# A change to a kernel

A Trainium2 kernel in raw Bass. Each change is traced through the code before it is run; then its result is given, and at the end why.

## The inputs

From the reference program:

~~~python
kernel_name = 'mk_decoder_preln_d1_seqx_r4_06ee3f'
~~~

The reference program's inputs, by name, type and shape:

~~~text
x: float32 [2, 1024, 256]
ctx_1024: float32 [2, 77, 256]
mask_BxS2_ik0: int32 [2, 77]
L0_attn_W_in: float32 [256, 4096]
L0_attn_b_in: float32 [4096]
L0_attn_W_out: float32 [1024, 256]
L0_attn_b_out: float32 [256]
L0_xattn_Wq: float32 [256, 256]
L0_xattn_bq: float32 [256]
L0_xattn_Wk: float32 [256, 256]
L0_xattn_bk: float32 [256]
L0_xattn_Wv: float32 [256, 256]
L0_xattn_bv: float32 [256]
L0_xattn_Wo: float32 [256, 256]
L0_xattn_bo: float32 [256]
L0_ffn_gate_w: float32 [8, 256]
L0_ffn_rms_w: float32 [256]
L0_ffn_W1: float32 [8, 704, 256]
L0_ffn_W2: float32 [8, 704, 256]
L0_ffn_W3: float32 [8, 256, 704]
~~~

## The kernel

This version passes the check below. Parts that the changes do not touch are left out, as marked.

~~~python
from contextlib import ExitStack
import concourse.bass as bass
from concourse import mybir
ALU = mybir.AluOpType
ACT = mybir.ActivationFunctionType
AX = mybir.AxisListType
F32 = mybir.dt.float32
F32R = mybir.dt.float32r
BF16 = mybir.dt.bfloat16
U32 = mybir.dt.uint32
P = 128
B, T, D = 2, 1024, 256
H, DH = 16, 64
DC = D // P
NT = B * T // P
SB = T // P
HALF = T // 2
PAIRS = B * H // 2
QP = H // 2
NB = 2 * SB
NA = (SB - 2)
ROOTS = ((0, 2), (2, 4), (4, 6), (6, 7), (7, 8))
LOGS = ((0, 1), (1, 2), (2, 4), (4, 6), (6, 8))
def parts_until(parts, block):
    return next(i + 1 for i, (_, end) in enumerate(parts) if block < end)
EPS_D, EPS_LN, EPS_RMS = 1e-4, 1e-5, 1e-6
XH, XD = 16, D // 16
KC = 77
HPB = 4
HPC = XH // DC
LOGITS = ((0, 0, 0, 6), (1, 0, 6, 2), (1, 2, 8, 4), (2, 0, 12, 4))
LBANKS = ((0, 0, 6), (1, 6, 6), (2, 12, 4))
E, DE = 8, 704
NC = -(-DE // P)
DEH = DE // 2
ET = 2 * NT + E
NEG = -1e9
C_ID, C_SQ, C_ONES, C_SK, C_ROWS, C_LO, C_HM, C_IOTA, C_UNIT, C_W = 0, 128, 256, 320, 322, 323, 324, 332, 340, 341
R_TRI, R_ONES, R_POS, R_TILE, R_STEP, R_EXCL, R_SIGN, R_TOK = 0, P, 2 * P, 3 * P, 3 * P + ET, 3 * P + ET + NT, 3 * P + ET + NT + 9 * E, 3 * P + ET + NT + 10 * E
R_LANE = R_TOK + NT
R_PAD = R_LANE + 1
R_W = R_PAD + 1
# ... lines 43 to 70 left out
def program(nc, x, ctx_t, mask, w_in, b_in, w_out, w_x, b_cols, rows_in, gate_w, w1, w2, w3, consts, r_consts, out):
    with ExitStack() as ctx:
        def sb(name, shape, dt=F32):
            return ctx.enter_context(nc.sbuf_tensor(name, shape, dt))
        def psum(name, shape, dt=F32):
            return ctx.enter_context(nc.psum_tensor(name, shape, dt))
        def sem(name):
            return ctx.enter_context(nc.semaphore(name))
        ps_s = psum("ps_s", [P, 2, T])
        ps_o = psum("ps_o", [P, T])
        ps_p = psum("ps_p", [P, T])
        h_t = nc.dram_tensor("h_t", [PAIRS, P, T], F32, kind="Internal").ap()
        y_rows = nc.dram_tensor("y_rows", [NT * P + P, D], F32, kind="Internal").ap()
        acc = nc.dram_tensor("acc", [NT * P + P, D], F32, kind="Internal").ap()
# ... lines 85 to 101 left out
        q_hi = sb("q_hi", [P, T], F32R)
        k_hi = sb("k_hi", [P, T], F32R)
# ... lines 104 to 115 left out
        q32, k32, q_sq, v_t = qk, norms, qk_sq, qk_sq
# ... lines 117 to 159 left out
        def take(n):
            room_at[0] += n
            return room[:, room_at[0] - n:room_at[0]]
# ... lines 163 to 224 left out
        S_ = type("Sems", (), s)
        ident = cst[:, C_ID:C_ID + P]
        C_IN, CST_IN = 16 * (DC + 4 + 1 + 4 + 1 + 1), 16 * (1 + 8)
# ... lines 228 to 230 left out
        def _(sp):
            sp.dma_start(x_first[0], x[0].rearrange("(n p) d -> p n d", p=P)).then_inc(S_.x_in, 16)
            sp.dma_start(cst[:], consts).then_inc(S_.cst_in, 16)
            def load_weights(p, q, kind, raw, landed, split):
                if not (isinstance(p, int) and p == 0):
                    sp.wait_ge(S_.x_in, 16)
                    sp.wait_ge(split, 2 * p)
                src = w_in.rearrange("(c p) (q h k n) -> p c q h k n", p=P, h=2, k=2, n=P)
                for c in range(DC):
                    sp.dma_start(raw[:, c], src[:, c, bass.ds(q, 1), :, kind, :].rearrange(
                        "p q h n -> p (q h) n")).then_inc(landed, 16)
            def load_qk(p, q):
                load_weights(p, q, 0, raw_qk, S_.qk_in, S_.wqk_ok)
            def load_vg(p, q):
                load_weights(p, q, 1, raw_vg, S_.vg_in, S_.wvg_ok)
            def store_pair(p):
                sp.wait_ge(S_.x_in, 16)
                sp.wait_ge(S_.h_ok, p + 1)
                sp.dma_start(h_t[bass.ds(p, 1)].rearrange("a p t -> p (a t)"), o_raw[:]).then_inc(S_.h_out, 16)
# ... lines 250 to 288 left out
            for p in range(PAIRS - 4, PAIRS - 1):
                store_pair(p)
            sp.wait_ge(S_.av_blk, SB * (PAIRS - 1) + 4)
            sp.wait_ge(S_.add_ok, NA * (PAIRS - 1) + 2)
            sp.wait_ge(S_.addb_ok, NA * (PAIRS - 1) + 2)
            sp.dma_start(x_sb, x.rearrange("b (n p) d -> p (b n) d", p=P)).then_inc(S_.x2_in, 16)
            sp.wait_ge(S_.av_blk, SB * PAIRS)
            sp.wait_ge(S_.add_ok, NA * PAIRS)
            sp.wait_ge(S_.addb_ok, NA * PAIRS)
            sp.dma_start(rc, r_consts).then_inc(S_.rc_in, 16)
            sp.dma_start(w_o, w_out.rearrange("(q p) n -> p q n", p=P)).then_inc(S_.wo_in, 16)
            def load_tile(i):
                src = h_t.rearrange("(b q) p t -> b p q t", b=B)[bass.ds((i >> 3) & 1, 1), :, :, bass.ds((i & 7) * P, P)]
                sp.dma_start(h_tile, src.rearrange("b p q t -> p (b q) t")).then_inc(S_.ht_in, 16)
            def store_rows(i):
                sp.wait_ge(S_.x_in, 16)
                sp.wait_ge(S_.y_ok, i + 1)
                sp.dma_start(y_rows[bass.ds(i * P, P)], y_n).then_inc(S_.yr_out, 16)
                sp.wait_ge(S_.base_ok, i + 1)
                base_rows = x_sb[:, bass.ds(i, 1), :].rearrange("p a d -> p (a d)")
                sp.dma_start(acc[bass.ds(i * P, P)], base_rows).then_inc(S_.ab_out, 16)
            def load_expert(e, slot):
                for k, w in enumerate((w1, w2)):
                    sp.dma_start(w12[:, slot, k], w[bass.ds(e, 1)].rearrange("e (c p) n -> p (e c) n", p=P)).then_inc(S_.e_in, 16)
                sp.dma_start(w3_sb[:, slot, 0:NC - 1], w3[bass.ds(e, 1), 0:(NC - 1) * P].rearrange(
                    "e (n p) d -> p (e n) d", p=P)).then_inc(S_.e_in, 16)
                sp.dma_start(w3_sb[0:DE - (NC - 1) * P, slot, NC - 1], w3[bass.ds(e, 1), (NC - 1) * P:DE].rearrange(
                    "e p d -> p (e d)")).then_inc(S_.e_in, 16)
# ... lines 317 to 350 left out
        def _(pe):
# ... lines 352 to 378 left out
            def project_step(out, hi, lo, p, k, i):
                th, n, c = i // (3 * DC), i // DC % 3, i % DC
                w, xn_part = ((hi, xn_hi), (lo, xn_hi), (hi, xn_lo))[n]
                tok = ((p >> 3) & 1) * T + th * HALF
                return pe.matmul(out[:, th * HALF:(th + 1) * HALF], w[:, c, k, :], xn_part[:, c, bass.ds(tok, HALF)],
                                 start=n == c == 0, stop=n == 2 and c == DC - 1)
            STEPS = 2 * 3 * DC
            def project_qk(p, i0, i1, rows_before):
                for i in range(i0, i1):
# ... lines 388 to 393 left out
                    if i == STEPS:
                        pe.wait_ge(S_.q_ok, p + 1)
                    mm = project_step(ps_p, wqk_hi, wqk_lo, p, i // STEPS, i % STEPS)
                    if i == STEPS - 1:
# ... lines 398 to 400 left out
            def project_first():
                pe.wait_ge(S_.wqk_ok, 2)
                for k, out in enumerate((ps_p, ps_s[:, 1])):
                    for i in range(STEPS):
                        if k == 0 and i % (STEPS // 2) == 0:
                            pe.wait_ge(S_.xnt_ok, 2 + 2 * (i // (STEPS // 2)))
                        mm = project_step(out, wqk_hi, wqk_lo, 0, k, i)
                    mm.then_inc((S_.q_proj, S_.k_proj)[k], 1)
            def norm_q(n):
                pe.wait_ge(S_.sqq_ok, n + 1)
                if not (isinstance(n, int) and n == 0):
                    pe.wait_ge(S_.max_ok, NB * n - 1)
                for th in range(2):
                    t = slice(th * HALF, (th + 1) * HALF)
                    mm = pe.matmul(ps_s[:, 0, t], cst[:, C_SQ:C_SQ + P], q_sq[:, t], start=True, stop=True)
                mm.then_inc(S_.norm_mm, 1)
            def norm_k(n, out):
                pe.wait_ge(S_.sqk_ok, n + 1)
                if not (isinstance(n, int) and n == 0):
                    pe.wait_ge(S_.qn_ok, n + 1)
                for b in range(SB):
                    mm = pe.matmul(out[:, 2 * b:2 * b + 2], k_sq[:, b * P:(b + 1) * P], cst[:, C_SK:C_SK + 2], start=True, stop=True)
                mm.then_inc(S_.k2_mm, 1)
            def project_v(n, keys):
                pe.wait_ge(S_.wvg_ok, 2 * n + 2)
                if keys is not None:
                    pe.wait_ge(S_.k_cp, keys)
                else:
                    pe.wait_ge(S_.q_ok, 1)
                for i in range(STEPS):
                    mm = project_step(ps_p, wvg_hi, wvg_lo, n, 0, i)
                mm.then_inc(S_.v_proj, 1)
            def project_g(n, out, keys=None):
                if keys is not None:
                    pe.wait_ge(S_.k_cp, keys)
                else:
                    pe.wait_ge(S_.max_ok, NB * n + NB)
                for i in range(STEPS):
                    mm = project_step(out, wvg_hi, wvg_lo, n, 1, i)
                mm.then_inc(S_.g_proj, 1)
            def turn_v(n):
                pe.wait_ge(S_.vt_ok, n + 1)
                if isinstance(n, int) and n == 0:
                    pe.wait_ge(S_.k2_ok, 1)
                else:
                    pe.wait_ge(S_.oraw_ok, n)
                for b in range(SB):
                    mm = pe.transpose(ps_o[:, b * P:(b + 1) * P], v_t[:, b * P:(b + 1) * P], ident)
                mm.then_inc(S_.v_turned, 1)
            def distances(n, b):
# ... lines 451 to 462 left out
                for th in range(2):
                    if fill and b:
                        pe.wait_ge((S_.fill_ok, S_.max_ok)[th], (b, 2 * b)[th])
                    t = slice(th * HALF, (th + 1) * HALF)
                    terms = ((k_hi[:, s_blk], q_hi), (k_hi[:, s_blk], q_lo), (k_lo[:, s_blk], q_hi), (k_n[:], q_n))
                    for i, (k, q) in enumerate(terms):
                        for h in range(2):
# ... lines 470 to 473 left out
                if not fill:
                    mm.then_inc(S_.s_ready, 1)
            def values(n, b):
                if b == 0:
                    pe.wait_ge(S_.v_ok, n + 1)
                if b in [start for start, _ in LOGS]:
                    pe.wait_ge(S_.w_ok, len(LOGS) * n + parts_until(LOGS, b))
                for th in range(2):
                    t = slice(th * HALF, (th + 1) * HALF)
                    for h in range(2):
                        r = slice(h * DH, (h + 1) * DH)
                        mm = pe.matmul(ps_o[r, t], v_pair[:, b, r], wts[:, h, b, t], start=b == 0, stop=b == SB - 1)
                mm.then_inc(S_.av_blk, 1)
            def row_sums(n, turned):
                pe.wait_ge(S_.add_ok, NA * (n + 1))
                pe.wait_ge(S_.addb_ok, NA * (n + 1))
                if turned:
                    pe.wait_ge(S_.vt_ok, n + 2)
                else:
                    pe.wait_ge(S_.rln_ok, n)
                for th in range(2):
                    t = slice(th * HALF, (th + 1) * HALF)
                    for h in range(2):
                        mm = pe.matmul(ps_p[h * DH:(h + 1) * DH, t], cst[:, C_ONES:C_ONES + DH], acc_w[:, h, t], start=True, stop=True)
                mm.then_inc(S_.sum_mm, 1)
            def pair(p, first=False, ahead=2):
                if ahead == 0:
                    context()
                for b in range(SB):
                    values(p, b)
                    if ahead == 2 and b >= 2:
                        project_qk(p + 2, 4 * (b - 2), 4 * (b - 1), None if first else p)
                    if ahead >= 1:
                        distances(p + 1, b)
                if ahead >= 1:
                    if ahead == 1:
                        pe.wait_ge(S_.rln_ok, p)
                    project_v(p + 1, p + 3 if ahead == 2 else PAIRS)
                    if ahead == 2:
                        norm_q(p + 2)
                    project_g(p + 1, ps_s[:, 1])
                    turn_v(p + 1)
                row_sums(p, ahead >= 1)
                if ahead == 2:
                    norm_k(p + 2, ps_s[:, 0])
            pe.wait_ge(S_.cst_in, CST_IN)
# ... lines 520 to 524 left out
            norm_k(0, ps_o)
            for b in range(SB):
                distances(0, b)
                if b == 0:
# ... lines 529 to 539 left out
            norm_k(1, ps_s[:, 0])
            pair(0, first=True)
            with pe.Fori(1, PAIRS - 2) as p:
                pair(p)
            pair(PAIRS - 2, ahead=1)
            pair(PAIRS - 1, ahead=0)
            bank_a, bank_b, bank_x = ps_o[:, 0:512], ps_o[:, 512:1024], ps_s[:, 1, 512:1024]
            def attn_out(i, part, n):
                if part == 0:
                    if n == 0:
                        pe.wait_ge(S_.oraw_ok, PAIRS)
                        pe.wait_ge(S_.wo_in, 16)
                    else:
                        pe.wait_ge(S_.x1_ok, i)
                    pe.wait_ge(S_.ht_in, 16 * (i + 1))
                for q in range(part * H // 4, (part + 1) * H // 4):
                    mm = pe.matmul(bank_a[:, 0:D], h_tile[:, q, :], w_o[:, q, :], start=q == 0, stop=q == H // 2 - 1)
                if part:
                    mm.then_inc(S_.y_mm, 1)
            def turn_x(i, n):
                pe.wait_ge(S_.xn2_ok, i + 1)
                if 1 <= n <= 2:
                    pe.wait_ge(S_.qt_ok, i)
                if n >= 3:
                    pe.wait_ge(S_.gl_ok, i - 2)
                for c in range(DC):
                    mm = pe.transpose(bank_b[:, c * P:(c + 1) * P], xn2[:, c * P:(c + 1) * P], ident)
                mm.then_inc(S_.xt_mm, 1)
            def query(i):
                pe.wait_ge(S_.xnt2_ok, i + 1)
                for c in range(DC):
                    for cc in range(DC):
                        mm = pe.matmul(bank_b[:, c * P:(c + 1) * P], w_x_sb[:, 0, cc, c * P:(c + 1) * P], xn2_t[:, cc, :],
                                       start=cc == 0, stop=cc == DC - 1)
                mm.then_inc(S_.q_mm, 1)
            def logits(i, n):
# ... lines 576 to 581 left out
                for bank, at, h, heads in LOGITS:
                    c, h0 = h // HPC, h % HPC
                    rhs = k_blk[:, bass.ds(((i >> 3) & 1) * DC + c, 1), h0:h0 + heads, :].rearrange("p a h k -> p (a h k)")
                    at = (bank % 2) * HALF + at * KC
                    mm = pe.matmul(ps_s[:, bank // 2, at:at + heads * KC], q_t[:, c, :], rhs, start=True, stop=True)
                mm.then_inc(S_.lg_mm, 1)
            def turn_p(i, k, n):
                if k == 0:
                    pe.wait_ge(S_.exp_ok, i + 1)
                    if n == 0:
                        pe.wait_ge(S_.rln_ok, PAIRS)
                if n >= 1 or k >= 2:
                    pe.wait_ge((S_.pta_ok, S_.ptd_ok)[k % 2], 2 * i + k // 2)
                for j in range(HPB):
                    mm = pe.transpose(ps_p[0:KC, (k % 2) * HALF + j * P:(k % 2) * HALF + (j + 1) * P], lg[:, HPB * k + j, :], ident)
                mm.then_inc(S_.pt_mm, 1)
            def x_values(i, n):
                if n >= 1:
                    pe.wait_ge(S_.x2_ok, i)
                pe.wait_ge(S_.pta_ok, 2 * i + 2)
                pe.wait_ge(S_.ptd_ok, 2 * i + 2)
                for h in range(XH):
                    mm = pe.matmul(bank_x[:, h * (XD + 1):(h + 1) * (XD + 1)], p_t[:, h, :],
                                   v_x[:, bass.ds((i >> 3) & 1, 1), h, :], start=True, stop=True)
                mm.then_inc(S_.avx_mm, 1)
            def turn_o(i):
                pe.wait_ge(S_.o_ok, i + 1)
                for c in range(DC):
                    mm = pe.transpose(bank_x[:, c * P:(c + 1) * P], o_x.rearrange("p h d -> p (h d)")[:, c * P:(c + 1) * P], ident)
                mm.then_inc(S_.ot_mm, 1)
            def x_out(i):
                pe.wait_ge(S_.ot_ok, i + 1)
                for c in range(DC):
                    mm = pe.matmul(bank_x[:, 0:D], o_t[:, c, :], w_x_sb[:, 3, c, :], start=c == 0, stop=c == DC - 1)
                mm.then_inc(S_.out_mm, 1)
            def turn_y(i, queries):
                pe.wait_ge(S_.y_ok, i + 1)
                if queries:
                    pe.wait_ge(S_.qt_ok, i + 3)
                for c in range(DC):
                    mm = pe.transpose(bank_b[:, c * P:(c + 1) * P], y_n[:, c * P:(c + 1) * P], ident)
                mm.then_inc(S_.yt_mm, 1)
            def gates(i):
                pe.wait_ge(S_.yt_ok, i + 1)
                for c in range(DC):
                    mm = pe.matmul(bank_b[:, 0:E], y_tile[:, c, :], gate_sb[:, c, :], start=c == 0, stop=c == DC - 1)
                mm.then_inc(S_.gl_mm, 1)
            def step(t, n, s1=True, s2=True, s3=True, s4=True):
                if s3:
                    turn_p(t - 2, 0, n - 2)
# ... lines 632 to 654 left out
            for t in range(4):
                step(t, t, s2=t >= 1, s3=t >= 2, s4=t >= 3)
            with pe.Fori(4, NT) as t:
                step(t, 4)
            for t in range(NT, NT + 3):
                step(t, 4, s1=False, s2=t <= NT, s3=t <= NT + 1)
            pe.wait_ge(S_.rc_in, 16)
            pe.wait_ge(S_.a_ok, 1)
            pe.wait_ge(S_.l_ok, NT)
            rank = ps_s[:, 0, 0:(NT + 1) * E]
            a_flat = a17.rearrange("p n e -> p (n e)")
            pe.matmul(rank, sums[:, 0:P], a_flat, start=True, stop=True)
            for j in range(1, NT + 1):
                mm = pe.matmul(rank[:, j * E:], sums[:, P:2 * P], a_flat[:, 0:(NT + 1 - j) * E], start=False,
                               stop=True, skip_group_check=True)
            mm.then_inc(S_.rank_mm, 1)
            pe.wait_ge(S_.oh2_ok, 1)
# ... lines 672 to 675 left out
            def turn_in(i, par, k):
                pe.wait_ge((S_.yg_even, S_.yg_odd)[par], 16 * (k + 1))
                if not (isinstance(i, int) and i == 0):
                    pe.wait_ge(S_.ytt_ok, i)
                for c in range(DC):
                    mm = pe.transpose(ps_o[:, c * P:(c + 1) * P], y_in[:, par, c * P:(c + 1) * P], ident)
                mm.then_inc(S_.yt2_mm, 1)
            def up_gate(i, par, j, slot, lead):
                if not lead:
                    pe.wait_ge(S_.hm_ok, 2 * i + j - 1)
                for k in range(2):
                    for c in range(DC):
                        mm = pe.matmul(ps_s[:, k, j * HALF:j * HALF + DEH], y_tt[:, par, c],
                                       w12[:, bass.ds(slot, 1), k, c, j * DEH:(j + 1) * DEH], start=c == 0, stop=c == DC - 1)
                mm.then_inc(S_.ug_mm, 1)
# ... lines 691 to 703 left out
            def down(i, par, slot, lead):
                pe.wait_ge(S_.hta_ok, i + 1)
                pe.wait_ge(S_.htd_ok, i + 1)
                if not lead:
                    pe.wait_ge(S_.o_ok2, i)
                for n in range(NC):
                    m = min(P, DE - n * P)
                    mm = pe.matmul(ps_o[:, HALF:HALF + D], h_tt[0:m, par, n], w3_sb[0:m, bass.ds(slot, 1), n],
                                   start=n == 0, stop=n == NC - 1)
                mm.then_inc(S_.w3_mm, 1)
            def slot_of(i):
                return pe.value_load(tab_i[0:1, bass.ds(ET + i, 1)], min_val=0, max_val=1)
            def expert_tile(i, par, k, n, last=False):
                slot = slot_of(i)
                count = pe.value_load(tab_i[0:1, bass.ds(i, 1)], min_val=64, max_val=64 * E)
# ... lines 719 to 742 left out
            mm.then_inc(S_.wslot_mm, 1)
            with pe.Fori(1, pairs - 1) as k:
                expert_tile(2 * k, 0, k, 2)
                expert_tile(2 * k + 1, 1, k, 2)
            expert_tile(2 * pairs - 2, 0, pairs - 1, 2)
            expert_tile(2 * pairs - 1, 1, pairs - 1, 2, last=True)
            turn_h(2 * pairs - 1, 1, False)
            down(2 * pairs - 1, 1, slot_of(2 * pairs - 1), False)
        @block.vector
        def _(dve):
# ... lines 753 to 758 left out
            def row_stats(b):
                dve.wait_ge((S_.x_in, S_.xb_in)[b], 16)
                for i in range(SB):
                    bn = dve.bn_stats(stats[:, b * SB + i, :], x_first[b][:, i, :])
                bn.then_inc(S_.stats_ok, 1)
            def row_aggr(b):
                dve.wait_ge(S_.stats_ok, b + 1)
                for i in range(b * SB, (b + 1) * SB):
                    bn = dve.bn_aggr(mean_var[:, i, :], stats[:, i, :])
                bn.then_inc(S_.aggr_ok, 1)
            def row_rstd(b):
                dve.wait_ge(S_.std_ok, b + 1)
                dve.reciprocal(rstd[:, b * SB:(b + 1) * SB], std[:, b * SB:(b + 1) * SB]).then_inc(S_.rstd_ok, 1)
            def turned_low(k):
                n, c = k // DC, k % DC
                src = ps_s[:, k // 2, (k % 2) * HALF:(k % 2 + 1) * HALF] if n < 2 else ps_o[:, (k % 2) * HALF:(k % 2 + 1) * HALF]
                dve.wait_ge(S_.xh_ok, k + 1)
                dve.tensor_tensor(xn_lo[:, c, n * HALF:(n + 1) * HALF], src, xn_hi[:, c, n * HALF:(n + 1) * HALF].bitcast(F32),
                                  ALU.subtract).then_inc(S_.xnt_ok, 1)
# ... lines 778 to 780 left out
            dve.wait_ge(S_.rstd_ok, 1)
            for i in range(SB):
                bn = dve.tensor_scalar(xn[0][:, i, :], x_first[0][:, i, :], mean_var[:, i, 0:1], rstd[:, i:i + 1],
                                       ALU.subtract, ALU.mult)
# ... lines 785 to 794 left out
            def bias(k, p):
                return b_pair[:, k, bass.ds(p & (QP - 1), 1)]
            def copy_q(n):
                dve.wait_ge(S_.q_proj, n + 1)
                if not (isinstance(n, int) and n == 0):
                    dve.wait_ge(S_.sqq_ok, n)
                dve.tensor_scalar(q32[:], ps_p[:], bias(0, n), -2.0, ALU.add, ALU.mult).then_inc(S_.q_ok, 1)
            def copy_k(n):
                dve.wait_ge(S_.k_proj, n + 1)
                if not (isinstance(n, int) and n == 0):
                    dve.wait_ge(S_.sqk_ok, n)
                dve.tensor_scalar(k32[:], ps_s[:, 1] if isinstance(n, int) and n == 0 else ps_p[:], bias(1, n), None, ALU.add).then_inc(S_.k_cp, 1)
            def split_high(n):
                dve.wait_ge(S_.q_ok, n + 1)
                dve.wait_ge(S_.k_cp, n + 1)
                dve.tensor_copy(q_hi[:], q32[:])
                dve.tensor_copy(k_hi[:], k32[:]).then_inc(S_.hi_ok, 1)
            def split_low(n):
                dve.wait_ge(S_.hi_ok, n + 1)
                dve.tensor_tensor(q_lo[:], q32[:], q_hi[:].bitcast(F32), ALU.subtract)
                dve.tensor_tensor(k_lo[:], k32[:], k_hi[:].bitcast(F32), ALU.subtract).then_inc(S_.split_ok, 1)
            def norm_rows(n):
                dve.wait_ge(S_.norm_mm, n + 1)
                dve.tensor_copy(q_n[:], ps_s[:, 0]).then_inc(S_.qn1, 1)
                dve.wait_ge(S_.qn1, n + 1)
                dve.scalar_tensor_tensor(out=q_n[:], in0=q_n[:].bitcast(F32), scalar=cst[:, C_LO:C_LO + 1], in1=ps_s[:, 0],
                                         op0=ALU.mult, op1=ALU.add).then_inc(S_.qn_ok, 1)
            def copy_k2(n):
                dve.wait_ge(S_.k2_mm, n + 1)
                dve.tensor_copy(k2[:], ps_o[:, 0:NB] if isinstance(n, int) and n == 0 else ps_s[:, 0, 0:NB]).then_inc(S_.k2_ok, 1)
            def copy_vt(n, normed):
                dve.wait_ge(S_.v_proj, n + 1)
                dve.wait_ge(S_.norm_mm, normed)
                dve.tensor_scalar(v_t[:], ps_p[:], bias(2, n), None, ALU.add).then_inc(S_.vt_ok, 1)
            def copy_g(n):
                dve.wait_ge(S_.g_proj, n + 1)
                g = vg[:, bass.ds(n & 1, 1)].rearrange("p a t -> p (a t)")
                dve.tensor_scalar(g, ps_p[:] if isinstance(n, int) and n == 0 else ps_s[:, 1], bias(3, n), None, ALU.add).then_inc(S_.g_ok, 1)
            def copy_v(n):
                dve.wait_ge(S_.v_turned, n + 1)
                dve.tensor_copy(v_pair.rearrange("p b d -> p (b d)"), ps_o[:]).then_inc(S_.v_ok, 1)
            def copy_values(n):
                dve.wait_ge(S_.av_blk, SB * (n + 1))
                if not (isinstance(n, int) and n == 0):
                    dve.wait_ge(S_.h_out, 16 * n)
                dve.tensor_copy(o_raw[:], ps_o[:]).then_inc(S_.oraw_ok, 1)
            def add_first(n):
                dve.wait_ge(S_.w_ok, len(LOGS) * n + parts_until(LOGS, 1))
                if not (isinstance(n, int) and n == 0):
                    dve.wait_ge(S_.sum_mm, n)
                for h in range(2):
                    dve.tensor_tensor(acc_w[:, h], wts[:, h, 0], wts[:, h, 1], ALU.add).then_inc(S_.add0_ok, 1)
            def add_second(n, b):
                dve.wait_ge(S_.w_ok, len(LOGS) * n + parts_until(LOGS, b))
                if b == 2:
                    dve.wait_ge(S_.add0_ok, 2 * n + 2)
                else:
                    dve.wait_ge(S_.addb_ok, NA * n + b - 2)
                dve.tensor_tensor(acc_w[:, 1], acc_w[:, 1], wts[:, 1, b], ALU.add).then_inc(S_.addb_ok, 1)
            def guard(n, b, free):
                if not (isinstance(n, int) and n == 0) and b <= 1:
                    dve.wait_ge(S_.add0_ok, 2 * n)
                if free is not None:
                    dve.wait_ge(S_.addb_ok, free)
                dve.wait_ge(S_.s_ready, SB * (n - 1) + b + 1)
                if free is not None:
                    dve.wait_ge(S_.add_ok, free)
                for h in range(2):
                    dve.tensor_scalar(wts[:, h, b, :], ps_s[:, h, :], k2[:, 2 * b + h:2 * b + h + 1], 0.0,
                                      ALU.add, ALU.max).then_inc(S_.max_ok, 1)
            def guard_halves(b):
                for th in range(2):
                    t = slice(th * HALF, (th + 1) * HALF)
                    dve.wait_ge(S_.fill_s, 2 * b + th + 1)
                    for h in range(2):
                        g = dve.tensor_scalar(wts[:, h, b, t], ps_s[:, h, t], k2[:, 2 * b + h:2 * b + h + 1], 0.0, ALU.add, ALU.max)
                        if th:
                            g.then_inc(S_.max_ok, 1)
                        elif h:
                            g.then_inc(S_.fill_ok, 1)
            def gate(n):
                dve.wait_ge(S_.gr_ok, n + 1)
                dve.wait_ge(S_.oraw_ok, n + 1)
                g = vg[:, bass.ds(n & 1, 1)].rearrange("p a t -> p (a t)")
                dve.tensor_tensor(o_raw[:], o_raw[:], g, ALU.mult).then_inc(S_.h_ok, 1)
            def context():
                dve.wait_ge(S_.c_in, C_IN)
                dve.tensor_scalar(mask_f[:].rearrange("p b k -> p (b k)"), mask_i[:], NEG, None, ALU.mult)
                dve.wait_ge(S_.kv_mm, 1)
                for b in range(B):
                    for c in range(DC):
                        kk = dve.tensor_scalar(k_raw[:, b * DC + c], ps_s[:, 0, (b * DC + c) * KC:(b * DC + c + 1) * KC],
                                               b_qk_x[:, DC + c:DC + c + 1], None, ALU.add)
                kk.then_inc(S_.k_ok, 1)
                dve.wait_ge(S_.k_ok, 1)
                for bc in range(B * DC):
                    dve.tensor_tensor(k_blk[:, bc], k_raw[:, bc].unsqueeze(1).broadcast_to([P, HPC, KC]),
                                      cst[:, C_HM:C_HM + HPC].unsqueeze(2).broadcast_to([P, HPC, KC]), ALU.mult)
                for b in range(B):
                    vv = dve.tensor_tensor(v_x[:, b, :, 0:XD], ps_s[0:KC, 0, HALF + b * D:HALF + (b + 1) * D].rearrange("p (h d) -> p h d", d=XD),
                                           brow[0:KC, 1].rearrange("p (h d) -> p h d", d=XD), ALU.add)
                vv.then_inc(S_.kv_ok, 1)
            def pair(p, first=False, ahead=2):
                if ahead >= 1:
                    dve.wait_ge(S_.k2_ok, p + 2)
                add_first(p)
                if ahead == 0:
                    context()
                for b in range(SB):
                    if b == 6 and not first:
                        gate(p - 1)
                    if b == 4 and ahead == 2:
                        copy_q(p + 2)
                    if b == 7 and ahead == 2:
                        copy_k(p + 2)
                    if b >= 2:
                        add_second(p, b)
                    if ahead >= 1:
                        guard(p + 1, b, NA * p + (b - 1) if b >= 2 else None)
                copy_values(p)
                if ahead == 2:
                    split_high(p + 2)
                if ahead >= 1:
                    copy_vt(p + 1, p + 3 if ahead == 2 else PAIRS)
                if ahead == 2:
                    norm_rows(p + 2)
                if ahead >= 1:
                    copy_g(p + 1)
                    copy_v(p + 1)
                if ahead == 2:
                    split_low(p + 2)
                    copy_k2(p + 2)
            row_stats(1)
            copy_q(0)
            row_aggr(1)
            copy_k(0)
            row_rstd(1)
            split_low(0)
            norm_rows(0)
            copy_k2(0)
            copy_vt(0, 1)
            for b in range(SB):
                if b == 4:
                    dve.wait_ge(S_.zero_out, 32)
                guard_halves(b)
                if b == 0:
                    copy_v(0)
                if b == 3:
                    copy_q(1)
                    turned_low(4)
                    turned_low(5)
                if b == 4:
                    turned_low(6)
                    turned_low(7)
            copy_k(1)
            split_high(1)
            norm_rows(1)
            copy_g(0)
            split_low(1)
            copy_k2(1)
            pair(0, first=True)
            with dve.Fori(1, PAIRS - 2) as p:
                pair(p)
            pair(PAIRS - 2, ahead=1)
            pair(PAIRS - 1, ahead=0)
            dve.wait_ge(S_.x2_in, 16)
            dve.tensor_tensor(x_sb, x_sb, brow[:, 0:1].broadcast_to([P, NT, D]), ALU.add).then_inc(S_.xb_ok, 1)
            bank_a, bank_b, bank_x = ps_o[:, 0:512], ps_o[:, 512:1024], ps_s[:, 1, 512:1024]
            def xt(i):
                return x_sb[:, bass.ds(i, 1), :].rearrange("p a d -> p (a d)")
# ... lines 965 to 978 left out
            def norm_x(i, n):
                dve.wait_ge(S_.r1_ok, i + 1)
                dve.wait_ge(S_.mv_ok, i + 1)
                if n >= 1:
                    dve.wait_ge(S_.xt_mm, i)
                dve.tensor_scalar(xn2, x1s, mv2[:, 0, 0:1], r2[:, 0:1], ALU.subtract, ALU.mult).then_inc(S_.xn2_ok, 1)
            def copy_xt(i):
                dve.wait_ge(S_.xt_mm, i + 1)
                dve.tensor_copy(xn2_t.rearrange("p c t -> p (c t)"), bank_b[:, 0:D]).then_inc(S_.xnt2_ok, 1)
            def copy_xq(i):
                dve.wait_ge(S_.q_mm, i + 1)
                for c in range(DC):
                    q = dve.tensor_scalar(q_t[:, c], bank_b[:, c * P:(c + 1) * P], b_qk_x[:, c:c + 1], XD ** -0.5, ALU.add, ALU.mult)
                q.then_inc(S_.qt_ok, 1)
# ... lines 993 to 1007 left out
            def probs_t(i, k, n):
                dve.wait_ge(S_.pt_mm, 4 * i + k + 1)
                if n >= 1:
                    dve.wait_ge(S_.avx_mm, i)
                dve.tensor_copy(p_t[:, HPB * k:HPB * (k + 1), :].rearrange("p h t -> p (h t)"),
                                ps_p[0:KC, HALF:2 * HALF]).then_inc(S_.ptd_ok, 1)
            def divide(i):
                dve.wait_ge(S_.avx_mm, i + 1)
                av = bank_x[:, 0:XH * (XD + 1)].rearrange("p (h d) -> p h d", d=XD + 1)
                dve.reciprocal(den[:], av[:, :, XD]).then_inc(S_.den_ok, 1)
                dve.wait_ge(S_.den_ok, i + 1)
                dve.tensor_tensor(o_x, av[:, :, 0:XD], den[:].unsqueeze(2).broadcast_to([P, XH, XD]), ALU.mult).then_inc(S_.o_ok, 1)
            def copy_o(i):
                dve.wait_ge(S_.ot_mm, i + 1)
                dve.tensor_copy(o_t.rearrange("p c t -> p (c t)"), bank_x[:, 0:D]).then_inc(S_.ot_ok, 1)
            def residual2(i, n):
                dve.wait_ge(S_.out_mm, i + 1)
                if n >= 1:
                    dve.wait_ge(S_.base_ok, i)
                dve.wait_ge(S_.x1b_ok, i + 1)
                dve.tensor_tensor(x2s, xt(i), bank_x[:, 0:D], ALU.add).then_inc(S_.x2_ok, 1)
                dve.wait_ge(S_.x2_ok, i + 1)
                dve.bn_stats(st2[:, 1, :], x2s).then_inc(S_.st2_ok, 1)
            def moments2(i):
                dve.wait_ge(S_.xb_ok, 1)
                dve.wait_ge(S_.st2_ok, i + 1)
                dve.bn_aggr(mv2[:, 1, :], st2[:, 1, :]).then_inc(S_.mv2_ok, 1)
            def norm_x2(i, n):
                dve.wait_ge(S_.r2_ok, i + 1)
                if n >= 1:
                    dve.wait_ge(S_.base_ok, i)
                dve.tensor_scalar(xin, x2s, mv2[:, 1, 0:1], r2[:, 1:2], ALU.subtract, ALU.mult).then_inc(S_.xin_ok, 1)
            def expert_in(i, n):
                dve.wait_ge(S_.r3_ok, i + 1)
                if n >= 1:
                    dve.wait_ge(S_.yr_out, 16 * i)
                dve.scalar_tensor_tensor(out=y_n, in0=xin, scalar=r2[:, 2:3], in1=brow[:, 3], op0=ALU.mult,
                                         op1=ALU.mult).then_inc(S_.y_ok, 1)
            def copy_y(i):
                dve.wait_ge(S_.yt_mm, i + 1)
                dve.tensor_copy(y_tile.rearrange("p c t -> p (c t)"), bank_b[:, 0:D]).then_inc(S_.yt_ok, 1)
            def copy_gates(i):
                dve.wait_ge(S_.gl_mm, i + 1)
                dve.tensor_copy(gl[:, bass.ds(i, 1), :].rearrange("p a e -> p (a e)"), bank_b[:, 0:E]).then_inc(S_.gl_ok, 1)
            def step(t, n, s1=True, s2=True, s3=True, s4=True):
                if s3:
                    probs_t(t - 2, 1, n - 2)
# ... lines 1055 to 1082 left out
            for t in range(4):
                step(t, t, s2=t >= 1, s3=t >= 2, s4=t >= 3)
                if t == 0:
                    gate(PAIRS - 1)
                    dve.wait_ge(S_.h_ok, PAIRS)
            with dve.Fori(4, NT) as t:
                step(t, 4)
            for t in range(NT, NT + 3):
                step(t, 4, s1=False, s2=t <= NT, s3=t <= NT + 1)
            dve.wait_ge(S_.gl_ok, NT)
            for i in range(NT):
# ... lines 1094 to 1204 left out
            def read_slot_weights():
                part = ps_o[:, 256:256 + 3 * ET].rearrange("p (j e) -> p j e", j=3)
                dve.wait_ge(S_.wslot_mm, 1)
                dve.tensor_copy(w_slot[:], part[:, 0]).then_inc(S_.wslot_ok, 1)
                for j in (1, 2):
                    dve.wait_ge(S_.wslot_ok, j)
                    dve.tensor_tensor(w_slot[:], w_slot[:], part[:, j], ALU.add).then_inc(S_.wslot_ok, 1)
            def copy_in(i, par, n):
                dve.wait_ge(S_.yt2_mm, i + 1)
                if n >= 2:
                    dve.wait_ge(S_.ug_mm, 2 * i - 2)
                dve.tensor_copy(y_tt[:, par].rearrange("p c t -> p (c t)"), ps_o[:, 0:D]).then_inc(S_.ytt_ok, 1)
            def gated(i, par, j, n):
                dve.wait_ge(S_.silu_ok, 2 * i + j + 1)
                if j == 0 and n >= 2:
                    dve.wait_ge(S_.th_b, i - 1)
                t = slice(j * DEH, (j + 1) * DEH)
                dve.tensor_tensor(h_sb[:, par, t], s_up[:, t], ps_s[:, 1, j * HALF:j * HALF + DEH], ALU.mult).then_inc(S_.hm_ok, 1)
            def copy_h(i, par, n):
                dve.wait_ge(S_.th_b, i + 1)
                if n >= 2:
                    dve.wait_ge(S_.w3_mm, i - 1)
                m = DE - (NC - 1) * P
                dve.tensor_copy(h_tt[:, par, 4], ps_p[:, 4 * P:5 * P])
                dve.tensor_copy(h_tt[0:m, par, 5], ps_p[0:m, 5 * P:6 * P]).then_inc(S_.htd_ok, 1)
            def expert_tile(i, par, n, last=False):
                gated(i, par, 0, n)
                if n >= 1:
                    copy_h(i - 1, 1 - par, n - 1)
                gated(i, par, 1, n)
                if not last:
                    copy_in(i + 1, 1 - par, n + 1)
            weigh_slots(0)
            copy_in(0, 0, 0)
            expert_tile(0, 0, 0)
            weigh_slots(1)
            expert_tile(1, 1, 1)
            read_slot_weights()
            expert_tile(2, 0, 2)
            expert_tile(3, 1, 3)
            dve.wait_ge(S_.tab_ok, 1)
            pairs = dve.value_load(pairs_i[0:1, 0:1], min_val=NT - 2, max_val=ET // 2 - 2) + 2
            with dve.Fori(2, pairs - 1) as k:
                expert_tile(2 * k, 0, 3)
                expert_tile(2 * k + 1, 1, 3)
            expert_tile(2 * pairs - 2, 0, 3)
            expert_tile(2 * pairs - 1, 1, 3, last=True)
            copy_h(2 * pairs - 1, 1, 3)
        @block.scalar
        def _(act):
            act.wait_ge(S_.eps_ok, 1)
            def row_std(b):
                act.wait_ge(S_.aggr_ok, b + 1)
                act.activation(std[:, b * SB:(b + 1) * SB], mean_var[:, b * SB:(b + 1) * SB, 1], ACT.Sqrt,
                               bias=eps_ln[:, 0:1]).then_inc(S_.std_ok, 1)
            def turned_high(k):
                n, c = k // DC, k % DC
                src = ps_s[:, k // 2, (k % 2) * HALF:(k % 2 + 1) * HALF] if n < 2 else ps_o[:, (k % 2) * HALF:(k % 2 + 1) * HALF]
                act.wait_ge(S_.tr_ok, k + 1)
                act.activation(xn_hi[:, c, n * HALF:(n + 1) * HALF], src, ACT.Copy).then_inc(S_.xh_ok, 1)
            act.preload_act_table_set("sqrt_and_others")
            row_std(0)
            for k in range(4):
                turned_high(k)
            act.wait_ge(S_.q_ok, 1)
            act.activation(q_hi[:], q32[:], ACT.Copy)
            row_std(1)
            act.wait_ge(S_.k_cp, 1)
            act.activation(k_hi[:], k32[:], ACT.Copy).then_inc(S_.hi_ok, 1)
            def chunk(start, end):
                return wts[:, :, start:end, :].rearrange("p h b t -> p h (b t)")
            def rows(n):
                act.wait_ge(S_.sum_mm, n + 1)
                if not (isinstance(n, int) and n == 0):
                    act.wait_ge(S_.gr_ok, n)
                act.activation(rinv[:], ps_p[:], ACT.Ln, bias=eps_d[:, 0:1]).then_inc(S_.rln_ok, 1)
                act.wait_ge(S_.rln_ok, n + 1)
                act.activation(rinv[:], rinv[:], ACT.Exp, scale=-1.0).then_inc(S_.r_ok, 1)
            def roots(n):
                for start, end in ROOTS:
                    if isinstance(n, int) and start in (2, 4):
                        turned_high(start + 2)
                        turned_high(start + 3)
                    act.wait_ge(S_.max_ok, NB * n + 2 * end)
                    act.activation(chunk(start, end), chunk(start, end), ACT.Sqrt).then_inc(S_.sqrt_ok, 1)
            def weights(n, first):
                act.preload_act_table_set("natural_log_exp_and_others")
                for c, (start, end) in enumerate(LOGS):
                    act.wait_ge(S_.sqrt_ok, len(ROOTS) * n + parts_until(ROOTS, end - 1))
                    act.activation(chunk(start, end), chunk(start, end), ACT.Ln, bias=eps_d[:, 0:1]).then_inc(S_.ln_ok, 1)
                    act.wait_ge(S_.ln_ok, len(LOGS) * n + c + 1)
                    act.activation(chunk(start, end), chunk(start, end), ACT.Exp, scale=-2.0).then_inc(S_.w_ok, 1)
                    if c == 2 and not first:
                        rows(n - 1)
            roots(0)
            weights(0, True)
            with act.Fori(1, PAIRS) as p:
                roots(p)
                weights(p, False)
            rows(PAIRS - 1)
            def probs_t(i, k, n):
                act.wait_ge(S_.pt_mm, 4 * i + k + 1)
                if n >= 1:
                    act.wait_ge(S_.avx_mm, i)
                act.activation(p_t[:, HPB * k:HPB * (k + 1), :].rearrange("p h t -> p (h t)"), ps_p[0:KC, 0:HALF],
                               ACT.Copy).then_inc(S_.pta_ok, 1)
            def rstd_of(i, src, dst, scale, eps, logged, ready):
                act.activation(dst, src, ACT.Ln, bias=eps[:, 0:1], scale=scale).then_inc(logged, 1)
                act.wait_ge(logged, i + 1)
                act.activation(dst, dst, ACT.Exp, scale=-0.5).then_inc(ready, 1)
            def step(t, n, s1=True, s2=True, s3=True, s4=True):
                if s3:
                    probs_t(t - 2, 0, n - 2)
                if s4:
                    i = t - 3
                    act.wait_ge(S_.mv2_ok, i + 1)
                    if n >= 4:
                        act.wait_ge(S_.xin_ok, i)
                    rstd_of(i, mv2[:, 1, 1:2], r2[:, 1:2], 1.0, eps_ln, S_.lr2, S_.r2_ok)
                if s3:
                    probs_t(t - 2, 2, n - 2)
                if s4:
                    act.wait_ge(S_.xin_ok, i + 1)
                    if n >= 4:
                        act.wait_ge(S_.y_ok, i)
                    act.activation(sq_junk, xin, ACT.Square, accum_out=r2[:, 3:4]).then_inc(S_.ms_ok, 1)
                    act.wait_ge(S_.ms_ok, i + 1)
                    rstd_of(i, r2[:, 3:4], r2[:, 2:3], 1.0 / D, eps_rms, S_.lr3, S_.r3_ok)
                if s2:
                    act.wait_ge(S_.sub_ok, t)
                    act.activation(lg, lg, ACT.Exp).then_inc(S_.exp_ok, 1)
                if s1:
                    act.wait_ge(S_.mv_ok, t + 1)
                    if n >= 1:
                        act.wait_ge(S_.xn2_ok, t)
                    rstd_of(t, mv2[:, 0, 1:2], r2[:, 0:1], 1.0, eps_ln, S_.lr1, S_.r1_ok)
            for t in range(4):
                step(t, t, s2=t >= 1, s3=t >= 2, s4=t >= 3)
            with act.Fori(4, NT) as t:
                step(t, 4)
            for t in range(NT, NT + 3):
                step(t, 4, s1=False, s2=t <= NT, s3=t <= NT + 1)
            act.wait_ge(S_.dlt_ok, 1)
            act.activation(pw[:, 1], pw[:, 0], ACT.Exp).then_inc(S_.pe_ok, 1)
            def silu(i, j, n):
                act.wait_ge(S_.ug_mm, 2 * i + j + 1)
                if n >= 1:
                    act.wait_ge(S_.hm_ok, 2 * i + j - 1)
                act.activation(s_up[:, j * DEH:(j + 1) * DEH], ps_s[:, 0, j * HALF:j * HALF + DEH],
                               ACT.Silu).then_inc(S_.silu_ok, 1)
            def copy_h(i, par, n):
                act.wait_ge(S_.th_a, i + 1)
                if n >= 2:
                    act.wait_ge(S_.w3_mm, i - 1)
                act.activation(h_tt[:, par, 0:4].rearrange("p n t -> p (n t)"), ps_p[:, 0:4 * P], ACT.Copy).then_inc(S_.hta_ok, 1)
            def copy_out(i, par, k, n):
                act.wait_ge(S_.w3_mm, i + 1)
                if n >= 2:
                    act.wait_ge((S_.os_even, S_.os_odd)[par], 16 * k)
                act.wait_ge(S_.wslot_ok, 3)
                act.activation(o_sb[:, par], ps_o[:, HALF:HALF + D], ACT.Copy, scale=w_slot[:, bass.ds(i, 1)]).then_inc(S_.o_ok2, 1)
            def expert_tile(i, par, k, n):
                silu(i, 0, n)
                if n >= 1:
                    copy_h(i - 1, 1 - par, n - 1)
                silu(i, 1, n)
                if n >= 1:
                    copy_out(i - 1, 1 - par, k if par else k - 1, n - 1)
# ... lines 1373 to 1377 left out
            pairs = act.value_load(pairs_i[0:1, 0:1], min_val=NT - 2, max_val=ET // 2 - 2) + 2
            with act.Fori(2, pairs) as k:
                expert_tile(2 * k, 0, k, 3)
                expert_tile(2 * k + 1, 1, k, 3)
# ... lines 1382 to 1384 left out
        def _(pool):
            unit = cst[:, C_UNIT:C_UNIT + 1].broadcast_to([P, T])
            def split_w(n, raw, hi, lo, landed, done, projected, width):
                pool.wait_ge(landed, 16 * DC * (n + 1))
                if not (isinstance(n, int) and n == 0):
                    pool.wait_ge(projected, n)
                out_hi, out_lo = (w[:].rearrange("p c k (h d) -> p c h k d", d=DH) for w in (hi, lo))
# ... lines 1392 to 1400 left out
            def split_qk(n):
                split_w(n, raw_qk, wqk_hi, wqk_lo, S_.qk_in, S_.wqk_ok, S_.k_proj, 0)
            def split_vg(n):
                split_w(n, raw_vg, wvg_hi, wvg_lo, S_.vg_in, S_.wvg_ok, S_.g_proj, 0)
            def square_q(n, turned):
                pool.wait_ge(S_.q_ok, n + 1)
                if turned is not None:
                    pool.wait_ge(S_.v_turned, turned)
                pool.tensor_tensor(q_sq[:], q32[:], q32[:], ALU.mult).then_inc(S_.sqq_ok, 1)
            def square_k(n):
                pool.wait_ge(S_.k_cp, n + 1)
                if not (isinstance(n, int) and n == 0):
                    pool.wait_ge(S_.k2_mm, n)
                pool.tensor_tensor(k_sq[:], k32[:], k32[:], ALU.mult).then_inc(S_.sqk_ok, 1)
            def add_block(n, b):
                pool.wait_ge(S_.w_ok, len(LOGS) * n + parts_until(LOGS, b))
                if b == 2:
                    pool.wait_ge(S_.add0_ok, 2 * n + 1)
                else:
                    pool.wait_ge(S_.add_ok, NA * n + b - 2)
                pool.tensor_tensor(acc_w[:, 0], acc_w[:, 0], wts[:, 0, b], ALU.add).then_inc(S_.add_ok, 1)
            def gate_rows(n):
                pool.wait_ge(S_.r_ok, n + 1)
                g = vg[:, bass.ds(n & 1, 1)].rearrange("p a t -> p (a t)")
                pool.wait_ge(S_.g_ok, n + 1)
                pool.tensor_tensor(g, g, rinv[:], ALU.mult).then_inc(S_.gr_ok, 1)
            def pair(p, first=False, ahead=2, later=3):
                for b in range(2, SB):
                    if b == 4 and not first:
                        gate_rows(p - 1)
                    add_block(p, b)
                if ahead == 2:
                    square_q(p + 2, p + 1)
                    square_k(p + 2)
                    if later == 3:
                        split_qk(p + 3)
                    split_vg(p + 2)
# ... lines 1438 to 1443 left out
            pool.wait_ge(S_.rstd_ok, 2)
            for i in range(SB):
                bn = pool.tensor_scalar(xn[1][:, i, :], x_first[1][:, i, :], mean_var[:, SB + i, 0:1], rstd[:, SB + i:SB + i + 1],
                                        ALU.subtract, ALU.mult)
            bn.then_inc(S_.xnb_ok, 1)
# ... lines 1449 to 1451 left out
            split_vg(1)
            pair(0, first=True)
            with pool.Fori(1, PAIRS - 3) as p:
                pair(p)
            pair(PAIRS - 3, later=2)
            pair(PAIRS - 2, ahead=1)
            pair(PAIRS - 1, ahead=0)
            gate_rows(PAIRS - 1)
            pool.wait_ge(S_.gr_ok, PAIRS)
            pool.wait_ge(S_.c_in, C_IN)
            def step(t, s1=True, s2=True, s4=True):
                if s4:
                    i = t - 3
# ... lines 1465 to 1474 left out
            for t in range(4):
                step(t, s2=t >= 1, s4=t >= 3)
            with pool.Fori(4, NT) as t:
                step(t)
            for t in range(NT, NT + 3):
                step(t, s1=False, s2=t <= NT)
            def fetch(k, par, n):
                i = 2 * k + par
# ... lines 1483 to 1491 left out
                pool.indirect_dma_start(out=y_in[:, par], out_offset=None, in_=y_rows,
                                        in_offset=bass.IndirectOffsetOnAxis(ap=tok_now[:, par:par + 1], axis=0)).then_inc(q, 16)
            def put(k, par, first=False):
                i = 2 * k + par
                now = S_.put_first if first else (S_.put_even, S_.put_odd)[par]
# ... lines 1497 to 1516 left out
            for par in range(2):
                fetch(1, par, 1)
            put(0, 0, True)
            fetch(2, 0, 1)
            put(0, 1, True)
            fetch(2, 1, 1)
            put(1, 0)
            with pool.Fori(3, pairs) as k:
                fetch(k, 0, 1)
                put(k - 2, 1)
# ... lines 1527 to 1531 left out
def kernel(x, ctx_1024, mask_BxS2_ik0, L0_attn_W_in, L0_attn_b_in, L0_attn_W_out, L0_attn_b_out,
           L0_xattn_Wq, L0_xattn_bq, L0_xattn_Wk, L0_xattn_bk, L0_xattn_Wv, L0_xattn_bv, L0_xattn_Wo, L0_xattn_bo,
           L0_ffn_gate_w, L0_ffn_rms_w, L0_ffn_W1, L0_ffn_W2, L0_ffn_W3):
    import numpy as np
    import concourse.bacc as bacc
    from concourse.bass_utils import run_bass_kernel_spmd
    a = np.asarray
# ... lines 1539 to 1554 left out
    }
    nc = bacc.Bacc("TRN2", target_bir_lowering=False, num_devices=1)
    laid_out = {n: np.ascontiguousarray(v) for n, v in laid_out.items()}
    args = [nc.dram_tensor(f"in_{n}", v.shape, mybir.dt.from_np(v.dtype), kind="ExternalInput").ap() for n, v in laid_out.items()]
    out = nc.dram_tensor("out_y", (B, T, D), F32, kind="ExternalOutput").ap()
# ... lines 1560 to 1563 left out
~~~

## The check

Each version is built for the chip and then run in the instruction-level simulator with its race detector on. The run must end, and the outputs must be finite and agree with the reference within bounds. A version can fail by a data race, a semaphore race, a deadlock, NaN or inf, wrong values, a read of memory that it has not written, or a refusal by the build. The simulator fills memory that was never written with NaN and refuses most reads of bytes that still belong to an earlier tile. The race detector takes semaphore waits and drains, with what follows from them, as order. Queue order serves between TensorE's matmuls and transposes, except in the row-tile case below; on another engine it does not order a compute instruction's write after an earlier compute instruction's read, whatever the distance. It also counts as data races, when nothing orders them, two engines on one PSUM bank and 32-partition quadrant, reads included; two matmuls from different row tiles of one tiling mode into one bank and quadrant; and two Pool instructions in which different Q7 cores both read or both write the same 16 partitions, the cores being counted from each operand's start partition. A wait on an engine's compute instruction covers its earlier compute instructions. Most reads of SBUF or PSUM bytes last written under another tensor's name are refused, padding included.

## Change 1, to the kernel above

~~~diff
--- before.py
+++ after.py
@@ -912,8 +912,6 @@
                     if ahead >= 1:
                         guard(p + 1, b, NA * p + (b - 1) if b >= 2 else None)
                 copy_values(p)
-                if ahead == 2:
-                    split_high(p + 2)
                 if ahead >= 1:
                     copy_vt(p + 1, p + 3 if ahead == 2 else PAIRS)
                 if ahead == 2:
@@ -1280,9 +1278,17 @@
                 act.activation(rinv[:], ps_p[:], ACT.Ln, bias=eps_d[:, 0:1]).then_inc(S_.rln_ok, 1)
                 act.wait_ge(S_.rln_ok, n + 1)
                 act.activation(rinv[:], rinv[:], ACT.Exp, scale=-1.0).then_inc(S_.r_ok, 1)
-            def roots(n):
+            def split_high(n):
+                act.wait_ge(S_.q_ok, n + 1)
+                act.wait_ge(S_.s_ready, SB * (n - 1))
+                act.activation(q_hi[:], q32[:], ACT.Copy)
+                act.wait_ge(S_.k_cp, n + 1)
+                act.activation(k_hi[:], k32[:], ACT.Copy).then_inc(S_.hi_ok, 1)
+            def roots(n, ahead=False):
                 for start, end in ROOTS:
-                    if isinstance(n, int) and start in (2, 4):
+                    if ahead and end == SB:
+                        split_high(n + 1)
+                    if isinstance(n, int) and n == 0 and start in (2, 4):
                         turned_high(start + 2)
                         turned_high(start + 3)
                     act.wait_ge(S_.max_ok, NB * n + 2 * end)
@@ -1298,9 +1304,11 @@
                         rows(n - 1)
             roots(0)
             weights(0, True)
-            with act.Fori(1, PAIRS) as p:
-                roots(p)
+            with act.Fori(1, PAIRS - 1) as p:
+                roots(p, ahead=True)
                 weights(p, False)
+            roots(PAIRS - 1)
+            weights(PAIRS - 1, False)
             rows(PAIRS - 1)
             def probs_t(i, k, n):
                 act.wait_ge(S_.pt_mm, 4 * i + k + 1)
~~~

### Trace

1. The hunks in order.
   - DVE `pair`: the call `split_high(p + 2)` goes. It read q32 and k32, wrote q_hi and k_hi, waited on q_ok and k_cp, and incremented hi_ok.
   - ACT: a new `split_high(n)` waits on q_ok, s_ready and k_cp, runs two Copy activations into q_hi and k_hi, and increments hi_ok.
   - ACT `roots`: a new `ahead` flag puts that call before the (7, 8) chunk. The `turned_high` guard gains `n == 0`.
   - ACT driver: the loop becomes `Fori(1, PAIRS - 1)` with `ahead=True`, and pair PAIRS-1 = 15 is peeled off.
   - Everything touched is SBUF. There is no new buffer and no PSUM access.

2. Trip counts. PAIRS = 16. The removed DVE calls ran for p = 0..13, so n = 2..15. The new calls run in `roots(p, ahead=True)` for p = 1..14, giving n = 2..15. n = 0 stays on the ACT prologue and n = 1 on the DVE call `split_high(1)` before `pair(0)`. hi_ok therefore still reaches 16, one increment per n.

3. Peeled tail. `roots(PAIRS - 1)` now receives an int, and the old guard would have run `turned_high(4..7)` again, waiting on tr_ok and rewriting xn_hi. The new test `isinstance(n, int) and n == 0` excludes 15. `weights(15, False)` calls `rows(14)`, whose int 14 still takes the gr_ok wait. Nothing is lost or doubled here.

4. Operand legality. ACT Copy from F32 SBUF to F32R q_hi and k_hi is the same form as the prologue's `act.activation(q_hi[:], q32[:], ACT.Copy)`. The low part is computed from the actual high part, `q32[:] - q_hi[:].bitcast(F32)`, so the split remains consistent if the two engines round differently. The Trainium skill lists copy among the cheap filler functions present in every activation table set, so a Copy before the last Sqrt needs no particular set.

5. Does ACT read q32 and k32 after they are written? At p = 1, n = 2: the waits are q_ok >= 3 and k_cp >= 3. `copy_q(2)` and `copy_k(2)` run in DVE `pair(0)` at b = 4 and b = 7 and supply the third increments. At p = 7, n = 8: both waits are 9, met in `pair(6)`. At p = 14, n = 15: both are 16, met in `pair(13)`, the last with `ahead == 2`. Each Copy has its own producer's wait ahead of it.

6. Does ACT overwrite q_hi or k_hi while TensorE still reads pair n-1? The new line is `act.wait_ge(S_.s_ready, SB * (n - 1))`. `distances` increments s_ready only when not filling, and fill belongs to pair 0 with fill_s. Each pair from 1 contributes eight, as `guard`'s wait `SB * (n - 1) + b + 1` confirms. For n = 2 the wait is 8, all of distances(1). For n = 8 it is 56, through distances(7). For n = 15 it is 112, through distances(14). The last read of the old halves is complete in each case.

7. Does it overwrite them while DVE's `split_low(n - 1)` is reading? `split_low(1)` precedes `pair(0)`, hence `copy_q(2)`. For later n, `split_low(n - 1)` ends `pair(n - 3)`, and `copy_q(n)` is in `pair(n - 2)`. The q_ok wait is on a later DVE instruction and, under the check's rule, covers earlier ones. The same wait orders ACT's n = 2 write after DVE's `split_high(1)` write.

8. Can DVE overwrite q32 or k32 while ACT reads? The next writers are `copy_q(n + 1)` and `copy_k(n + 1)` in DVE `pair(n - 1)`. `split_low(n)` at the end of `pair(n - 2)` waits `hi_ok, n + 1`. That increment is on the second ACT Copy, and a wait on it covers the first Copy too. Both reads are done before the rewrite. Pool's squares only read these buffers alongside.

9. Waits lost with the removed block: q_ok p+3 and k_cp p+3, on DVE itself. `split_low(p + 2)` reads q32 and k32, which DVE wrote. Is that read-after-write still ordered? The Trainium skill warns that the DRAIN after every VectorE op does not make a same-engine read-after-write safe, and under the check's rule this one needs a wait or an explicit drain. `split_low` waits on hi_ok, and ACT incremented that only after waiting q_ok and k_cp, so the order follows through ACT. `copy_vt` keeps v_proj and norm_mm, and `norm_rows` keeps norm_mm. For k2, `guard(p + 1, 7)` comes after `copy_k`, so the removed waits never covered its reads. `project_g` waits `max_ok, NB * n + NB`, and `copy_g` waits g_proj before `copy_k2`.

10. TensorE reads of the new halves. The waits in `distances` are partly left out. The printed `split_low` increments split_ok after hi_ok, and the low halves it writes are also needed by `distances`. A wait on split_ok would therefore include the ACT writes. No printed line has TensorE relying directly on DVE's removed copy.

11. Is hi_ok open to a semaphore race with two incrementing engines? Count 1 is ACT n = 0, count 2 is DVE n = 1, which follows `split_low(0)`'s wait for 1. Count 3 is ACT n = 2, behind q_ok 3, which DVE gives only after `split_low(1)`'s wait for 2. Afterwards each ACT increment sits behind a `copy_q` that follows the previous DVE wait. No later increment can satisfy an earlier wait.

12. Can ACT hang before chunk (7, 8) of pair p? It waits q_ok p+2, s_ready 8p and k_cp p+2. All come from the other engines' `pair(p - 1)`. TensorE there does values(p-1, 7), needing w_ok from `weights(p - 1)`, already issued on ACT. It then does project_qk and distances(p, 7); the latter's score space depends on `guard(p, 6)`. `guard(p, 7)` itself already waits s_ready 8p and follows `copy_k(p + 1)` on DVE, so the old max_ok wait implied the same events. Some `project_qk` waits are left out; its printed call carries `rows_before = p - 1`, matching rln counts from earlier ACT work.

13. Reverse direction: DVE at the end of `pair(p)` waits hi_ok p+3 from `roots(p + 1)`. ACT must first finish `weights(p)`, for p >= 1 with `rows(p - 1)`, which needs sum_mm p from TensorE `pair(p - 1)`, and then chunks up to (6, 7), which need guards already issued earlier in DVE `pair(p)`. Nothing there needs `split_low(p + 2)`. At p = 13, roots(14) supplies hi_ok 16. No cycle forms.

14. Late overlays. Some SP loads and buffer allocations are left out. The final split (n = 15) is consumed by `split_low(15)` and distances(15), both before the x_sb load's `av_blk` wait of 124, so ACT's accesses finish within the old lifetimes.

15. Weighing. No fault follows from the printed lines. The riskiest new access is the ACT write into q_hi against distances of the previous pair, closed by `act.wait_ge(S_.s_ready, SB * (n - 1))`. The opposite hazard is closed by `dve.wait_ge(S_.hi_ok, n + 1)`. The forecast is a pass, with residual risk in the unprinted waits.

Verdict before the run: it passes the check (chance of passing: 88 in 100).

### Result

The version passed the check. It also gave the right result on a Trainium2 chip.

## Why change 1 passed

A near version failed with a data race:

~~~text
PsumBankConflict: PSUM bank conflict (core 0): Activation READ(ps_o) and the earlier PE WRITE(ps_o) both use PSUM bank 4, partitions 0-31, and nothing orders them: the earlier instruction is PE instruction #3581 and engine Activation is only synchronized with PE instructions through #3520.
Prior Instruction I-1515 :  PE Matmult out=[dt.float32@ps_o_set:[[1024, 64], [1, 512]]] in=[dt.float32@wts_set+5120:[[16384, 128], [1, 512]], dt.float32@g_r_set+640:[[1024, 128], [1, 64]]] start_tensor_calc=False stop_tensor_calc=False tile_size=(128, 64) tile_position=(0, 0) 
[cut]
~~~

From that version to this one:

~~~diff
--- before.py
+++ after.py
@@ -1289,5 +1289,5 @@
                     if ahead and end == SB:
                         split_high(n + 1)
-                    if isinstance(n, int) and start in (2, 4):
+                    if isinstance(n, int) and n == 0 and start in (2, 4):
                         turned_high(start + 2)
                         turned_high(start + 3)
~~~

The peeled call `roots(PAIRS - 1)` is the weak place. In the loop `n` is not an int, so the old guard `isinstance(n, int) and start in (2, 4)` fired only for `roots(0)`. Peeling pair 15 passes an int. `isinstance(n, int) and n == 0 and start in (2, 4)` keeps `turned_high(4)` to `turned_high(7)` in pair 0.

The near version lacks `n == 0`, so `roots(15)` calls them again. For k = 4 to 7, `src` is half of `ps_o`, and the `tr_ok` wait was met long before. The message shows this: Activation READ(ps_o) against a PE matmul into bank 4, partitions 0-31, with nothing ordering them. That matmul has no start or stop flag and reads `wts` at 5120, which is 5 × 1024, so it is `values` at b = 5, h = 0. The read is likely `turned_high(4)`, against likely `values(14, 5)`; the message names neither pair. The one-bank, one-quadrant rule is in the message and the Trainium skill.

The moved copies hold through `act.wait_ge(S_.s_ready, SB * (n - 1))`, which covers the old halves' last TensorE reads, and `hi_ok`, which holds `split_low` and so the next `copy_q` behind ACT. No run shown removes those two.

The trace in hindsight. The forecast was right. Step 3 decided it: it saw that int 15 would satisfy the old guard and that `n == 0` stops it. It named only "waiting on tr_ok and rewriting xn_hi", and left out the `ps_o` read that the near run reported.

Step 1 is false in "Everything touched is SBUF": the edited guard governs `turned_high`, whose source for k = 4 to 7 is `ps_o`. Step 12 is false at p = 1 in "carries `rows_before = p - 1`": `pair(0, first=True)` passes None.

Recounts hold: `s_ready` 8, 56, 112; `hi_ok` 16; `av_blk` 124. Step 10 and parts of 12 and 14 rested on left-out lines; the passing run settles those doubts for the checker.

To carry over. When an iteration is peeled from a hardware loop, its index becomes a Python int: check every `isinstance(n, int)` test in the called helpers, and which PSUM banks the newly enabled branch would touch.
